# A change to a kernel

A Trainium2 kernel in raw Bass. Each change is traced through the code before it is run; then its result is given, and at the end why.

## The inputs

From the reference program:

~~~python
kernel_name = 'mk_adj_resnorm_d2_adj_r2_edbdba'
_drawn_inputs = setup_inputs
def setup_inputs(seed: int=0):
    np.random.seed(seed)
    _w = jnp.asarray
    def _rec_inputs():
        import jax
        import jax.numpy as jnp
        _gk = jax.random.key(seed)
        x = -0.0005207 + 1.001 * jax.random.normal(jax.random.fold_in(_gk, 1), (8192, 128), jnp.float32)
        _a = jax.random.bernoulli(jax.random.fold_in(_gk, 2), 0.000488281, (8192, 8192))
        _a = jnp.logical_or(_a, jnp.swapaxes(_a, -1, -2))
        _a = jnp.logical_or(_a, jnp.eye(8192, dtype=bool))
        adj = _a.astype(jnp.int32)
        return (x, adj)
    x, adj = _rec_inputs()
    def _L0_gnn_setup():
        import jax, jax.numpy as jnp
        import numpy as np
        ALPHA = 0.2
        MASK_VAL = -9000000000000000.0
        key = jax.random.key(seed)
        k1, k2, k3, k4 = jax.random.split(key, 4)
        N, Fin, Fout = (4096, 128, 128)
        h = jax.random.normal(k1, (N, Fin), dtype=jnp.float32)
        adj = jax.random.randint(k2, (N, N), 0, 2, dtype=jnp.int32)
        W = jax.random.normal(k3, (Fin, Fout), dtype=jnp.float32) * 0.06
        a = jax.random.normal(k4, (2 * Fout, 1), dtype=jnp.float32) * 0.06
        return {'h': h, 'adj': adj, 'W': W, 'a': a}
    _L0_gnn_all = _L0_gnn_setup()
    _L0_gnn_in = {k: v for k, v in _L0_gnn_all.items() if k in ('W', 'a')}
    del _L0_gnn_all
    def _L1_gnn_setup():
        import jax, jax.numpy as jnp
        import numpy as np
        N = 8192
        F_IN = 128
        F_OUT = 128
        key = jax.random.key(seed)
        k1, k2, k3 = jax.random.split(key, 3)
        x = jax.random.normal(k1, (N, F_IN), dtype=jnp.float32)
        adj = jax.random.randint(k2, (N, N), 0, 2, dtype=jnp.int32)
        stdv = np.sqrt(6.0 / (2 * F_IN + F_OUT)).astype(np.float32)
        weight = jax.random.uniform(k3, (2 * F_IN, F_OUT), dtype=jnp.float32, minval=-stdv, maxval=stdv)
        bias = jnp.zeros((F_OUT,), dtype=jnp.float32)
        return {'x': x, 'adj': adj, 'weight': weight, 'bias': bias}
    _L1_gnn_all = _L1_gnn_setup()
    _L1_gnn_in = {k: v for k, v in _L1_gnn_all.items() if k in ('weight', 'bias')}
    del _L1_gnn_all
    return {'x': x, 'adj': adj, 'L0_gnn_W': _L0_gnn_in['W'], 'L0_gnn_a': _L0_gnn_in['a'], 'L1_gnn_weight': _L1_gnn_in['weight'], 'L1_gnn_bias': _L1_gnn_in['bias']}
def setup_inputs(seed=0):
    import zlib
    import numpy as np
    out = dict(_drawn_inputs(seed))
    spreads = {'L1_gnn_bias': (0.0, 0.1)}
    factors = {}
    for name, (base, spread) in spreads.items():
        noise = np.random.default_rng([zlib.crc32(name.encode()), seed]).standard_normal(out[name].shape)
        drawn = base * np.exp(spread * noise) if base else spread * noise
        out[name] = jnp.asarray(drawn.astype(out[name].dtype))
    for name, factor in factors.items():
        out[name] = (out[name] * factor).astype(out[name].dtype)
    return out
~~~

## The kernel

This version passes the check below. Parts that the changes do not touch are left out, as marked.

~~~python
from contextlib import ExitStack
import concourse.bass as bass
from concourse import mybir
ALU = mybir.AluOpType
ACT = mybir.ActivationFunctionType
AX = mybir.AxisListType
F32 = mybir.dt.float32
BF16 = mybir.dt.bfloat16
F16 = mybir.dt.float16
F8 = mybir.dt.float8e4
U16 = mybir.dt.uint16
I32 = mybir.dt.int32
P = 128
BITS = 16
WPT = P // BITS
TPG = 2
GROUP = TPG * P
WPG = TPG * WPT
UNIT = 16
HALF = 8
MASK_SLOTS = 4
BIG = 2.0 ** 80
X_SCALE = 2.0 ** 11
E_SCALE = 2.0 ** 14
F8_ONE = 2.0 ** -9
ADJ_SLOTS = 2
RING_1 = 4
EPS = 1e-5
ALPHA = 0.2
def adj_resnorm_kernel(nc, x, adj, w0, a0, w1, b1, consts, out):
    N, F = x.shape
    NG = N // GROUP
    NJ = N // P
    UPG = NJ // UNIT
    FD = F + 1
    ROW = 2 * FD
    XB = 4
    NX = NJ // XB
    COLS = UNIT * P
    WPU = UNIT * WPG
    s_dram = nc.dram_tensor("s_rows", [NJ, P], F32, kind="Internal").ap()
    x1_dram = nc.dram_tensor("x1_rows", [N, F], F32, kind="Internal").ap()
    parts_dram = nc.dram_tensor("x1_parts", [N, ROW], F16, kind="Internal").ap()
    ctx = ExitStack()
    with ctx:
        def sb(name, shape, dt):
            return ctx.enter_context(nc.sbuf_tensor(name, shape, dt))
        def sem(name):
            return ctx.enter_context(nc.semaphore(name))
        words = sb("words", [P, NG, NJ * WPG], U16)
        factors = sb("factors", [P, 2, NJ, ROW], F16)
# ... lines 52 to 58 left out
        one = sb("one", [P, 24], F32)
# ... lines 60 to 65 left out
        rows_y = sb("rows_y", [P, TPG, F], F32)
        parts = sb("parts", [P, TPG, ROW], F16)
        stats = sb("stats", [P, TPG, 6], F32)
        mv = sb("mv", [P, TPG, 2], F32)
        wh_top = sb("wh_top", [P, NX], F32)
        ident = consts_sb[:, 0:P]
        s_col, t_col, t_big, e_col, f_col, u_col, v_col, y_col, uy_col, vy_col, e_den, f_den = \
            (cols[:, k, :] for k in range(12))
        t_max, t_top, wh_max, wh_one, neg_t, neg_ft, inv_wh, scale_e, ones, sum_x = (one[:, k:k + 1] for k in range(10))
        minus_half, inv_den, flag, var_eps, rstd = (one[:, k:k + 2] for k in range(10, 20, 2))
        nd = row_sums[:, :, 0:FD]
        hidden = row_sums[:, :, 0:F]
        exp_in = part_sums[:, :, 0:F]
        wh = words[:, NG // 2:, :].rearrange("p g w -> p (g w)").bitcast(F32)[:, 0:NJ * F]\
            .rearrange("p (j f) -> p j f", f=F)
        early = words[:, 2:NG // 2, :].rearrange("p g w -> p (g w)").bitcast(F32)
        sizes, at, early_of = dict(product=2 * UNIT * F, x_in=2 * XB * F, x_t=2 * XB * F, wq=F + 2, w_turn=P, a_sb=2,
                                   s_turn=P, sum_xb=P), 0, {}
        for name, size in sizes.items():
            early_of[name] = early[:, at:at + size]
            at += size
        product = early_of["product"].rearrange("p (k j f) -> p k j f", k=2, f=F)
        x_in = early_of["x_in"].rearrange("p (k j f) -> p k j f", k=2, f=F)
        x_t = early_of["x_t"].rearrange("p (k n) -> p k n", k=2)
        wq, w_turn, a_sb, s_turn, sum_xb = (early_of[n] for n in ("wq", "w_turn", "a_sb", "s_turn", "sum_xb"))
        ring_1 = adj_ring[:, :, :, :].rearrange("p s t c -> p (s t c)").bitcast(BF16)\
            .rearrange("p (s j r) -> p s j r", s=RING_1, j=UNIT)
        turned = pos_ring[:, 0, :, :].rearrange("p j r -> p (j r)").bitcast(F32)[:, 0:2 * TPG * P]
        acc = [ctx.enter_context(nc.psum_tensor(f"acc{k}", [P, 512], F32)) for k in range(2 * TPG)]
        pack_ps = [ctx.enter_context(nc.psum_tensor(f"pack_ps{k}", [P, 512], F32)) for k in range(2)]
        turn_ps = [ctx.enter_context(nc.psum_tensor(f"turn_ps{k}", [P, 512], F32)) for k in range(2)]
        consts_in, w0_in, a0_in, w1_in, bias_in = (sem(n) for n in "consts_in w0_in a0_in w1_in bias_in".split())
        x_in_sem = [sem("x_in0"), sem("x_in1")]
        adj_in = [sem("adj_in0"), sem("adj_in1")]
        s_row_in = [sem("s_row_in0"), sem("s_row_in1")]
        rows_in, rows1_in = sem("rows_in"), sem("rows1_in")
        parts_in = [sem(f"parts_in{k}") for k in range(NJ // HALF)]
        s_out, x1_out, parts_out, y_out = (sem(n) for n in "s_out x1_out parts_out y_out".split())
        pack_w_ok, ones_ok, half_ok, tail_ok = (sem(n) for n in "pack_w_ok ones_ok half_ok tail_ok".split())
        w_turned, w_turn_ok, wa_made, wa_ok = (sem(n) for n in "w_turned w_turn_ok wa_made wa_ok".split())
        x_turned, x_t_ok, wh_made, wh_ok, top_ok = (sem(n) for n in "x_turned x_t_ok wh_made wh_ok top_ok".split())
        s_turned, s_turn_ok, sum_x_ok, sum_xb_ok = (sem(n) for n in "s_turned s_turn_ok sum_x_ok sum_xb_ok".split())
# ... lines 108 to 111 left out
        ef_ok, product_ok, high_ok, factors_ok = (sem(n) for n in "ef_ok product_ok high_ok factors_ok".split())
        packed, words_ok, unpacked = (sem(n) for n in "packed words_ok unpacked".split())
        score_ok, pos_ok, mask_ok, mask_used, acc_done = (sem(n) for n in "score_ok pos_ok mask_ok mask_used acc_done".split())
        pos_copied, neg_added, nd_ok, flag_ok, full_ok, inv_den_ok, hidden_ok, exp_in_ok, exp_ok, elu_ok = (
            sem(n) for n in "pos_copied neg_added nd_ok flag_ok full_ok inv_den_ok hidden_ok exp_in_ok exp_ok elu_ok".split())
        y_ok, stats_ok, mv_ok, var_ok, rstd_ok, x1_ok, high_part, low_part = (
            sem(n) for n in "y_ok stats_ok mv_ok var_ok rstd_ok x1_ok high_part low_part".split())
        mask1_ok, mask1_used, acc1_done, copied1, nd1_ok, inv1_ok, mean1_ok, turned1, turned1_ok, proj1_ok, xb1_ok = (
            sem(n) for n in ("mask1_ok mask1_used acc1_done copied1 nd1_ok inv1_ok mean1_ok turned1 turned1_ok "
                             "proj1_ok xb1_ok").split())
        y1_ok, stats1_ok, mv1_ok, var1_ok, rstd1_ok, out_ok = (
            sem(n) for n in "y1_ok stats1_ok mv1_ok var1_ok rstd1_ok out_ok".split())
        x_tiles = x.rearrange("(j p) f -> p j f", p=P)
# ... lines 125 to 133 left out
        def _(sp):
            def load_adj(g, c):
                sp.wait_ge(packed, UPG * g + c + 1)
                for t in range(TPG):
                    sp.dma_start(adj_ring[:, c % ADJ_SLOTS, t, :],
                                 adj_tiles[g, t, :, :, c * COLS:(c + 1) * COLS])\
                        .then_inc(adj_in[c % ADJ_SLOTS], 16)
            def load_s(g, slot):
                sp.dma_start(s_row[:, slot, :], s_rows[g, :].partition_broadcast(P)).then_inc(s_row_in[slot], 16)
            def store_x1(g):
                sp.wait_ge(x1_ok, TPG * (g + 1))
                sp.dma_start(x1_rows[g], rows_y[:, :, :]).then_inc(x1_out, 16)
                sp.wait_ge(low_part, g + 1)
                sp.dma_start(parts_rows[g], parts[:, :, :]).then_inc(parts_out, 16)
            def load_x(g, first=False):
                if not first:
                    sp.wait_ge(y_ok, g)
                sp.dma_start(rows_x[:, :, :], x_rows[g]).then_inc(rows_in, 16)
            sp.sem_inc(packed, ADJ_SLOTS)
            sp.dma_start(consts_sb[:, :], consts).then_inc(consts_in, 16)
            sp.dma_start(wq[:, 0:F], w0).then_inc(w0_in, 16)
            sp.dma_start(a_sb, a0.rearrange("(k f) o -> f (k o)", k=2), allow_slow_non_contiguous=True).then_inc(a0_in, 16)
            for k in range(2):
                sp.dma_start(x_in[:, k], x_tiles[:, XB * k:XB * (k + 1), :]).then_inc(x_in_sem[k], 16)
            load_adj(0, 0)
            load_adj(0, 1)
            with sp.Fori(1, NX // 2) as n:
                for k in range(2):
                    sp.wait_ge(wh_made, 2 * n + k - 1)
                    sp.dma_start(x_in[:, k], x_tiles[:, bass.ds(2 * XB * n + XB * k, XB), :]).then_inc(x_in_sem[k], 16)
            sp.dma_start(w1_sb[:, :, :], w1.rearrange("(k f) o -> f k o", k=2)).then_inc(w1_in, 16)
            sp.dma_start(bias_row[:, :], b1.partition_broadcast(P)).then_inc(bias_in, 16)
            sp.wait_ge(s_turn_ok, 1)
# ... lines 167 to 173 left out
            def group(g, slot, first=False, adj_next=True, s_next=True):
                if adj_next:
                    for c in range(UPG):
                        load_adj(g + 1, c)
                if not first:
                    store_x1(g - 1)
                    load_x(g)
                if s_next:
                    sp.wait_ge(score_ok, 8 * (g + 1))
                    load_s(g + 2, slot)
# ... lines 184 to 187 left out
            group(NG - 3, 1)
            group(NG - 2, 0, s_next=False)
            group(NG - 1, 1, adj_next=False, s_next=False)
            store_x1(NG - 1)
            sp.wait_ge(mask_used, 8 * NG + MASK_SLOTS)
            for k in range(NJ // HALF):
                if k == NJ // HALF - 1:
                    sp.wait_ge(parts_out, 16 * NG)
                elif k == 0:
                    sp.wait_ge(parts_out, 16 * NG)
                sp.dma_start(factors[:, 0, HALF * k:HALF * (k + 1), :], parts_tiles[:, HALF * k:HALF * (k + 1), :])\
                    .then_inc(parts_in[k], 16)
            sp.wait_ge(x1_out, 16 * NG)
            def rows_1(g):
                sp.dma_start(rows_x[:, :, :], x1_rows[g]).then_inc(rows1_in, 16)
            def store_1(g):
                sp.wait_ge(out_ok, TPG * (g + 1))
                sp.dma_start(out_rows[g], rows_y[:, :, :]).then_inc(y_out, 16)
# ... lines 206 to 214 left out
        def _(pool):
            pool.memset(minus_half, -0.5).then_inc(half_ok, 1)
            pool.wait_ge(t_top_ok, 1)
            pool.partition_all_reduce(t_max, t_top, P, bass.bass_isa.ReduceOp.max).then_inc(t_max_ok, 1)
            pool.wait_ge(wh_one_ok, 1)
            pool.partition_all_reduce(wh_max, wh_one, P, bass.bass_isa.ReduceOp.max).then_inc(wh_max_ok, 1)
            def inverse_deviation(n, mv_sem, var_sem, rstd_sem):
                pool.wait_ge(half_ok, 1)
                pool.wait_ge(mv_sem, n)
                pool.tensor_scalar(var_eps, mv[:, :, 1], EPS, None, ALU.add).then_inc(var_sem, TPG)
                pool.wait_ge(var_sem, n)
                pool.tensor_tensor(rstd, var_eps, minus_half, ALU.pow).then_inc(rstd_sem, 1)
            with pool.Fori(TPG, TPG * NG + 1, TPG) as n:
                inverse_deviation(n, mv_ok, var_ok, rstd_ok)
            with pool.Fori(TPG, TPG * NG + 1, TPG) as n:
                inverse_deviation(n, mv1_ok, var1_ok, rstd1_ok)
        @block.scalar
        def _(act):
            act.wait_ge(consts_in, 16)
            act.activation(pack_w[:, :], consts_sb[:, P:P + WPT], ACT.Copy).then_inc(pack_w_ok, 1)
            act.wait_ge(w_turned, 1)
            act.activation(w_turn, turn_ps[0][:, 0:P], ACT.Copy).then_inc(w_turn_ok, 1)
            act.wait_ge(wa_made, 1)
            act.activation(wq[:, F:F + 2], turn_ps[1][:, 0:2], ACT.Copy).then_inc(wa_ok, 1)
            def copy_turned(n, first=False):
                for k in range(2):
                    act.wait_ge(x_turned, 2 * n + k + 1)
                    if not first:
                        act.wait_ge(wh_made, 2 * n + k - 1)
                    act.activation(x_t[:, k, :], turn_ps[k][:, :], ACT.Copy).then_inc(x_t_ok, 1)
            copy_turned(0, True)
            with act.Fori(1, NX // 2) as n:
                copy_turned(n)
            act.wait_ge(s_turned, 1)
            act.activation(s_turn[0:NJ, :], turn_ps[0][0:NJ, 0:P], ACT.Copy).then_inc(s_turn_ok, 1)
            act.activation(sum_x, pack_ps[0][:, 0:1], ACT.Copy).then_inc(sum_x_ok, 1)
            act.wait_ge(neg_ok, 2)
            act.activation(e_col, t_col, ACT.Exp, bias=neg_t).then_inc(exp_cols_ok, 1)
            act.activation(f_col, t_col, ACT.Exp, bias=neg_ft, scale=ALPHA).then_inc(exp_cols_ok, 1)
            act.wait_ge(uy_ok, 2)
            act.activation(u_col, uy_col, ACT.Exp).then_inc(exp_cols_ok, 1)
            act.activation(v_col, vy_col, ACT.Exp).then_inc(exp_cols_ok, 1)
            act.wait_ge(t_big_ok, 1)
            def scores(g, slot, h):
                act.wait_ge(mask_used, 8 * g + h + 1)
                for j in range(HALF):
                    a = act.activation(pos_ring[:, h % MASK_SLOTS, j, :], s_row[:, slot, :], ACT.Relu,
                                       bias=t_big[:, h * HALF + j:h * HALF + j + 1], scale=BIG)
                a.then_inc(score_ok, 1)
            def copy_positive(g, first=False):
                if not first:
                    act.wait_ge(elu_ok, g)
                for b in range(TPG):
                    act.wait_ge(acc_done, 3 * g + 2 * b + 1)
                    act.activation(part_sums[:, b, :], acc[2 * b][:, 0:ROW], ACT.Copy,
                                   scale=u_col[:, bass.ds(TPG * g + b, 1)]).then_inc(pos_copied, 1)
            def exponential(g):
                act.wait_ge(exp_in_ok, g + 1)
                act.activation(exp_in, exp_in, ACT.Exp).then_inc(exp_ok, 1)
            def high_parts(g, first=False):
                act.wait_ge(x1_ok, TPG * (g + 1))
                if first:
                    act.wait_ge(tail_ok, 2)
                else:
                    act.wait_ge(parts_out, 16 * g)
                act.activation(parts[:, :, 0:F], rows_y[:, :, :], ACT.Copy, scale=X_SCALE).then_inc(high_part, 1)
            def group(g, slot, loads, first=False, second=False):
                act.wait_ge(s_row_in[slot], 16 * loads)
                for h in range(8):
                    scores(g, slot, h)
                    if h == 2 and not first:
                        copy_positive(g - 1, second)
                    if h == 4 and not first:
                        exponential(g - 1)
                    if h == 7 and not first:
                        high_parts(g - 1, second)
            act.wait_ge(s_row_in[0], 16)
            for c in range(UPG):
# ... lines 293 to 295 left out
                        .then_inc(high_ok, 1)
                for h in (2 * c, 2 * c + 1):
                    scores(0, 0, h)
            group(1, 1, 1, second=True)
            with act.Fori(1, NG // 2) as n:
                group(2 * n, 0, n + 1)
                group(2 * n + 1, 1, n + 1)
            copy_positive(NG - 1)
            exponential(NG - 1)
            high_parts(NG - 1)
            def copy_sums(g, first=False):
                if first:
                    act.wait_ge(elu_ok, NG)
                else:
                    act.wait_ge(nd1_ok, g)
                act.wait_ge(acc1_done, g + 1)
                act.activation(part_sums[:, 0, :], acc[0][:, 0:ROW], ACT.Copy).then_inc(copied1, 1)
                act.wait_ge(mask1_used, UPG * (g + 1) + RING_1)
                act.activation(part_sums[:, 1, :], acc[1][:, 0:ROW], ACT.Copy).then_inc(copied1, 1)
            def copy_turned_1(g, first=False):
                act.wait_ge(turned1, g + 1)
                if not first:
                    act.wait_ge(proj1_ok, g)
                act.activation(turned, turn_ps[0][:, :], ACT.Copy).then_inc(turned1_ok, 1)
# ... lines 320 to 325 left out
        def _(pe):
# ... lines 327 to 329 left out
            pe.wait_ge(w0_in, 16)
            pe.transpose(turn_ps[0][:, 0:P], wq[:, 0:F], ident).then_inc(w_turned, 1)
            pe.wait_ge(w_turn_ok, 1)
            pe.wait_ge(a0_in, 16)
            pe.matmul(turn_ps[1][:, 0:2], w_turn, a_sb, start=True, stop=True).then_inc(wa_made, 1)
            pe.wait_ge(wa_ok, 1)
            pe.wait_ge(ones_ok, 1)
            def wh_step(n, first=False, last=False):
                for k in range(2):
                    pe.wait_ge(x_in_sem[k], 16 * (n + 1))
                    if not first:
                        pe.wait_ge(x_t_ok, 2 * n + k - 1)
                    for j in range(XB):
                        m = pe.transpose(turn_ps[k][:, j * P:(j + 1) * P], x_in[:, k, j, :], ident)
                    m.then_inc(x_turned, 1)
                for k in range(2):
                    pe.wait_ge(x_t_ok, 2 * n + k + 1)
                    if not first:
                        pe.wait_ge(wh_ok, 2 * n + k - 1)
                    for j in range(XB):
                        pe.matmul(pack_ps[0][:, 0:1], x_in[:, k, j, :], ones, start=(first and k == 0 and j == 0),
                                  stop=(last and k == 1 and j == XB - 1))
                    for j in range(XB):
                        o = (j % 2) * (F + 2)
                        m = pe.matmul(acc[2 * k + j // 2][:, o:o + F + 2], x_t[:, k, j * P:(j + 1) * P], wq,
                                      start=True, stop=True)
                    m.then_inc(wh_made, 1)
            wh_step(0, first=True)
            with pe.Fori(1, NX // 2 - 1) as n:
                wh_step(n)
            wh_step(NX // 2 - 1, last=True)
            pe.wait_ge(wh_ok, NX)
            pe.transpose(turn_ps[0][0:NJ, 0:P], s_col, ident).then_inc(s_turned, 1)
            pe.wait_ge(pack_w_ok, 1)
            pe.wait_ge(sum_x_ok, 1)
            def packable(g, c, first=False):
                pe.wait_ge(adj_in[c % ADJ_SLOTS], 32 * (UPG // ADJ_SLOTS * g + c // ADJ_SLOTS + 1))
                if not first:
                    pe.wait_ge(words_ok, UPG * g + c - 1)
            def pack(c):
                for j in range(UNIT):
                    for t in range(TPG):
                        o = (j * TPG + t) * WPT
                        low_bytes = adj_ring[:, c % ADJ_SLOTS, t, j * P:(j + 1) * P].bitcast(F8)\
                            .rearrange("p (c b) -> p c b", b=4)[:, :, 0]
                        m = pe.matmul(pack_ps[c % 2][:, o:o + WPT], low_bytes, pack_w[:, :], start=True, stop=True)
                m.then_inc(packed, 1)
# ... lines 377 to 396 left out
            def group(g, first=False, last=False):
                for c in range(UPG):
                    for h in (2 * c, 2 * c + 1):
                        if first and h % 2 == 0:
                            pe.wait_ge(factors_ok, 2 * (c + 1))
                        if h % 2 and not last:
                            packable(g + 1, c)
                        multiply(g, h, first)
                    if not last:
                        pack(c)
# ... lines 407 to 411 left out
            def multiply_1(g, c, first=False):
                pe.wait_ge(mask1_ok, UPG * g + c + 1)
                for b in range(TPG):
                    if c == 0 and not first:
                        pe.wait_ge(copied1, TPG * (g - 1) + b + 1)
                    for j in range(UNIT):
                        jj = c * UNIT + j
                        if first and b == 0 and j % HALF == 0:
                            pe.wait_ge(parts_in[jj // HALF], 16)
                        m = pe.matmul(acc[b][:, 0:ROW], ring_1[:, c, j, b * P:(b + 1) * P], factors[:, 0, jj, :],
                                      start=(jj == 0), stop=(jj == NJ - 1))
                    if c == UPG - 1 and b == 0:
                        m.then_inc(acc1_done, 1)
                m.then_inc(mask1_used, 1)
            def turn_rows(g, first=False):
                pe.wait_ge(mean1_ok, TPG * (g + 1))
                pe.wait_ge(rows1_in, 16 * (g + 1))
                if not first:
                    pe.wait_ge(turned1_ok, g)
                for k, rows in enumerate((hidden, rows_x)):
                    for b in range(TPG):
                        m = pe.transpose(turn_ps[0][:, (TPG * k + b) * P:(TPG * k + b + 1) * P], rows[:, b, :], ident)
                m.then_inc(turned1, 1)
            def project(g, first=False):
                pe.wait_ge(turned1_ok, g + 1)
                if not first:
                    pe.wait_ge(y1_ok, g)
                for b in range(TPG):
                    for k in range(2):
                        m = pe.matmul(turn_ps[1][:, b * F:(b + 1) * F],
                                      turned[:, (TPG * k + b) * P:(TPG * k + b + 1) * P], w1_sb[:, k, :],
                                      start=(k == 0), stop=(k == 1))
                m.then_inc(proj1_ok, 1)
            def group_1(g, first=False, second=False):
                for c in range(UPG):
                    multiply_1(g, c, first)
                    if c == 0 and not first:
                        turn_rows(g - 1, second)
                    if c == 1 and not first:
                        project(g - 1, second)
# ... lines 452 to 459 left out
        def _(dve):
# ... lines 461 to 464 left out
            def copy_wh(n, k):
                dve.wait_ge(wh_made, 2 * n + k + 1)
                for half in range(2):
                    bank = acc[2 * k + half][:, 0:2 * (F + 2)].rearrange("p (j f) -> p j f", j=2)
                    j0 = 2 * XB * n + XB * k + 2 * half
                    dve.tensor_copy(wh[:, bass.ds(j0, 2), :], bank[:, :, 0:F])
                    d = dve.tensor_copy(cols[:, 0:2, bass.ds(j0, 2)], bank[:, :, F:F + 2].rearrange("p j k -> p k j"))
                d.then_inc(wh_ok, 1)
                dve.wait_ge(wh_ok, 2 * n + k + 1)
                dve.tensor_reduce(wh_top[:, bass.ds(2 * n + k, 1)], wh[:, bass.ds(2 * XB * n + XB * k, XB), :], AX.XY,
                                  ALU.max, apply_absolute_value=True).then_inc(top_ok, 1)
            with dve.Fori(0, NX // 2) as n:
                for k in range(2):
                    copy_wh(n, k)
            dve.tensor_reduce(t_top, t_col, AX.X, ALU.max).then_inc(t_top_ok, 1)
            dve.wait_ge(top_ok, NX)
            dve.tensor_reduce(wh_one, wh_top[:, :], AX.X, ALU.max).then_inc(wh_one_ok, 1)
            dve.tensor_scalar(t_big, t_col, BIG, None, ALU.mult).then_inc(t_big_ok, 1)
            dve.wait_ge(sum_x_ok, 1)
            dve.tensor_scalar(sum_xb, ident, 0.0, sum_x, ALU.mult, ALU.add).then_inc(sum_xb_ok, 1)
            dve.wait_ge(t_max_ok, 1)
            dve.tensor_scalar(neg_t, t_max, -1.0, None, ALU.mult).then_inc(neg_ok, 1)
            dve.tensor_scalar(neg_ft, t_max, -ALPHA, None, ALU.mult).then_inc(neg_ok, 1)
            dve.tensor_scalar(y_col, s_col, t_max, None, ALU.add).then_inc(y_ok_col, 1)
            dve.wait_ge(y_ok_col, 1)
            dve.tensor_scalar(uy_col, y_col, 1.0 - ALPHA, 0.0, ALU.mult, ALU.min).then_inc(uy_ok, 1)
# ... lines 491 to 499 left out
            for k, (col, den) in enumerate(((e_col, e_den), (f_col, f_den))):
                dve.tensor_scalar(den, col, E_SCALE, None, ALU.mult).then_inc(den_ok, 1)
                dve.wait_ge(den_ok, k + 1)
                dve.tensor_copy(factors[:, k, :, F], den).then_inc(den_hi_ok, 1)
                dve.wait_ge(den_hi_ok, 2 * k + 1)
                dve.tensor_tensor(factors[:, k, :, ROW - 1], den, factors[:, k, :, F], ALU.subtract)\
                    .then_inc(den_hi_ok, 1)
                dve.tensor_scalar(col, col, scale_e, None, ALU.mult).then_inc(ef_ok, 1)
            def copy_words(g, c):
                dve.wait_ge(packed, UPG * g + c + 1 + ADJ_SLOTS)
                dve.tensor_copy(words[:, g, c * WPU:(c + 1) * WPU], pack_ps[c % 2][:, 0:WPU]).then_inc(words_ok, 1)
            copy_words(0, 0)
            copy_words(0, 1)
            dve.wait_ge(mean_made, 1)
            dve.tensor_scalar(mean_row[:, 0:F], turn_ps[1][:, 0:F], 1.0 / N, inv_wh, ALU.mult, ALU.mult)\
                .then_inc(mean_ok, 1)
            def unpack(g, c, ring, slot):
                src = words[:, g, c * WPU:(c + 1) * WPU].rearrange("p (j w) -> p j w", j=UNIT)
                dst = ring[:, slot, :, :].bitcast(U16)
                for k in range(BITS):
                    to = dst[:, :, k * WPG:(k + 1) * WPG]
                    if k < 14:
                        d = dve.tensor_scalar(to, src, 14 - k, 0x4000, ALU.logical_shift_left, ALU.bitwise_and)
                    else:
                        d = dve.tensor_scalar(to, src, k - 14, 0x4000, ALU.logical_shift_right, ALU.bitwise_and)
                return d
            def masks(g, c, words_count):
                dve.wait_ge(mask_used, 8 * g + 2 * c + 2)
                dve.wait_ge(words_ok, words_count)
                unpack(g, c, neg_ring, c % 2).then_inc(unpacked, 1)
                dve.wait_ge(unpacked, UPG * g + c + 1)
                halves = [(8 * g + 2 * c + k, (2 * c + k) % MASK_SLOTS, neg_ring[:, c % 2, k * HALF:(k + 1) * HALF, :])
                          for k in range(2)]
                for m, slot, neg in halves:
                    dve.wait_ge(score_ok, m + 1)
                    dve.tensor_tensor(pos_ring[:, slot, :, :], pos_ring[:, slot, :, :], neg, ALU.min)\
                        .then_inc(pos_ok, 1)
                for m, slot, neg in halves:
                    dve.wait_ge(pos_ok, m + 1)
                    dve.tensor_tensor(neg, neg, pos_ring[:, slot, :, :], ALU.subtract).then_inc(mask_ok, 1)
            def split_factors(c):
                js = slice(c * UNIT, (c + 1) * UNIT)
                for k, col in enumerate((e_col, f_col)):
                    if c:
                        dve.wait_ge(factors_ok, 2 * c - 1 + k)
                    dve.tensor_tensor(product[:, k, :, :], wh[:, js, :],
                                      col[:, js].unsqueeze(2).to_broadcast([P, UNIT, F]), ALU.mult)\
                        .then_inc(product_ok, 1)
                for k in range(2):
                    dve.wait_ge(high_ok, 2 * c + k + 1)
                    dve.tensor_tensor(factors[:, k, js, FD:FD + F], product[:, k, :, :], factors[:, k, js, 0:F],
                                      ALU.subtract).then_inc(factors_ok, 1)
            def finish_sums(g):
                for b in range(TPG):
                    dve.wait_ge(pos_copied, TPG * g + b + 1)
                    if b == 0:
                        dve.wait_ge(acc_done, 3 * g + 2)
                    else:
                        dve.wait_ge(mask_used, 8 * (g + 1) + MASK_SLOTS)
                    dve.scalar_tensor_tensor(out=row_sums[:, b, :], in0=acc[2 * b + 1][:, 0:ROW],
                                             scalar=v_col[:, bass.ds(TPG * g + b, 1)], in1=part_sums[:, b, :],
                                             op0=ALU.mult, op1=ALU.add).then_inc(neg_added, 1)
                dve.wait_ge(neg_added, TPG * (g + 1))
                dve.tensor_tensor(nd, nd, row_sums[:, :, FD:ROW], ALU.add).then_inc(nd_ok, 1)
                dve.wait_ge(nd_ok, g + 1)
                dve.tensor_scalar(flag, row_sums[:, :, F], 0.0, None, ALU.is_equal).then_inc(flag_ok, 1)
                dve.wait_ge(flag_ok, g + 1)
                for b in range(TPG):
                    dve.scalar_tensor_tensor(out=nd[:, b, :], in0=mean_row[:, :], scalar=flag[:, b:b + 1],
                                             in1=nd[:, b, :], op0=ALU.mult, op1=ALU.add).then_inc(full_ok, 1)
                dve.wait_ge(full_ok, TPG * (g + 1))
                dve.reciprocal(inv_den, row_sums[:, :, F]).then_inc(inv_den_ok, 1)
                dve.wait_ge(inv_den_ok, g + 1)
                for b in range(TPG):
                    dve.tensor_scalar(hidden[:, b, :], hidden[:, b, :], inv_den[:, b:b + 1], wh_one,
                                      ALU.mult, ALU.mult).then_inc(hidden_ok, 1)
                dve.wait_ge(hidden_ok, TPG * (g + 1))
                dve.tensor_scalar(exp_in, hidden, 0.0, None, ALU.min).then_inc(exp_in_ok, 1)
            def residual(g, first=False):
                dve.wait_ge(exp_ok, g + 1)
                dve.scalar_tensor_tensor(out=hidden, in0=hidden, scalar=0.0, in1=exp_in, op0=ALU.max, op1=ALU.add)\
                    .then_inc(elu_ok, 1)
                dve.wait_ge(elu_ok, g + 1)
                dve.wait_ge(rows_in, 16 * (g + 1))
                if not first:
                    dve.wait_ge(x1_out, 16 * g)
                dve.scalar_tensor_tensor(out=rows_y[:, :, :], in0=hidden, scalar=-1.0, in1=rows_x[:, :, :],
                                         op0=ALU.add, op1=ALU.add).then_inc(y_ok, 1)
                dve.wait_ge(y_ok, g + 1)
                statistics(g, stats_ok, mv_ok)
            def statistics(g, stats_sem, mv_sem):
                for b in range(TPG):
                    dve.bn_stats(stats[:, b, :], rows_y[:, b, :]).then_inc(stats_sem, 1)
                dve.wait_ge(ones_ok, 1)
                dve.wait_ge(stats_sem, TPG * (g + 1))
                for b in range(TPG):
                    dve.bn_aggr(mv[:, b, :], stats[:, b, :]).then_inc(mv_sem, 1)
            def normalise(g, rstd_sem, done):
                dve.wait_ge(rstd_sem, g + 1)
                for b in range(TPG):
                    dve.tensor_scalar(rows_y[:, b, :], rows_y[:, b, :], mv[:, b, 0:1], rstd[:, b:b + 1],
                                      ALU.subtract, ALU.mult).then_inc(done, 1)
            def low_parts(g):
                dve.wait_ge(high_part, g + 1)
                dve.scalar_tensor_tensor(out=parts[:, :, FD:FD + F], in0=rows_y[:, :, :], scalar=X_SCALE,
                                         in1=parts[:, :, 0:F], op0=ALU.mult, op1=ALU.subtract).then_inc(low_part, 1)
            def group(g, last=False, second=False):
                for c in range(UPG):
                    masks(g, c, UPG * g + c + 1)
                    if not (last and c >= 2):
                        copy_words(g + c // 2 if c >= 2 else g, (c + 2) % UPG)
                    if c == 0:
                        finish_sums(g - 1)
                    elif c == 1:
                        residual(g - 1, second)
                    elif c == 2:
                        normalise(g - 1, rstd_ok, x1_ok)
                    else:
                        low_parts(g - 1)
            dve.wait_ge(ef_ok, 2)
            for c in range(UPG):
                split_factors(c)
                masks(0, c, c + 1)
                copy_words(c // 2, (c + 2) % UPG)
            dve.wait_ge(exp_cols_ok, 4)
            dve.wait_ge(mean_ok, 1)
            dve.wait_ge(one_row_ok, 1)
# ... lines 627 to 630 left out
            def masks_1(g, c):
                dve.wait_ge(mask1_used, UPG * g + c + 1)
                unpack(g, c, ring_1, c).then_inc(mask1_ok, 1)
# ... lines 634 to 657 left out
            def finish_layer_0():
                finish_sums(NG - 1)
                residual(NG - 1)
                normalise(NG - 1, rstd_ok, x1_ok)
                low_parts(NG - 1)
            finish_layer_0()
            for c in range(UPG):
                masks_1(0, c)
            dve.wait_ge(bias_in, 16)
            dve.wait_ge(x1_out, 16 * NG)
            def group_1(g, first=False):
                for c in range(UPG - 1):
                    masks_1(g, c)
                means_1(g - 1, first)
                masks_1(g, UPG - 1)
                output_1(g - 1, first)
# ... lines 674 to 678 left out
def kernel(x, adj, L0_gnn_W, L0_gnn_a, L1_gnn_weight, L1_gnn_bias):
# ... lines 680 to 689 left out
    for name, a in (("x", x), ("adj", adj), ("w0", L0_gnn_W), ("a0", L0_gnn_a), ("w1", L1_gnn_weight),
# ... lines 691 to 693 left out
        args.append(nc.dram_tensor(f"in_{name}", a.shape, _mybir.dt.from_np(a.dtype), kind="ExternalInput").ap())
    args.append(nc.dram_tensor("out_0", x.shape, _mybir.dt.float32, kind="ExternalOutput").ap())
# ... lines 696 to 699 left out
~~~

## The check

Each version is built for the chip and then run in the instruction-level simulator with its race detector on. The run must end, and the outputs must be finite and agree with the reference within bounds. A version can fail by a data race, a semaphore race, a deadlock, NaN or inf, wrong values, a read of memory that it has not written, or a refusal by the build. The simulator fills memory that was never written with NaN and refuses most reads of bytes that still belong to an earlier tile. The race detector takes semaphore waits and drains, with what follows from them, as order. Queue order serves between TensorE's matmuls and transposes, except in the row-tile case below; on another engine it does not order a compute instruction's write after an earlier compute instruction's read, whatever the distance. It also counts as data races, when nothing orders them, two engines on one PSUM bank and 32-partition quadrant, reads included; two matmuls from different row tiles of one tiling mode into one bank and quadrant; and two Pool instructions in which different Q7 cores both read or both write the same 16 partitions, the cores being counted from each operand's start partition. A wait on an engine's compute instruction covers its earlier compute instructions. Most reads of SBUF or PSUM bytes last written under another tensor's name are refused, padding included.

## Change 1, to the kernel above

~~~diff
--- before.py
+++ after.py
@@ -36,6 +36,7 @@
     ROW = 2 * FD
     XB = 4
     NX = NJ // XB
+    X_SLOTS = 4
     COLS = UNIT * P
     WPU = UNIT * WPG
     s_dram = nc.dram_tensor("s_rows", [NJ, P], F32, kind="Internal").ap()
@@ -68,24 +69,26 @@
         stats = sb("stats", [P, TPG, 6], F32)
         mv = sb("mv", [P, TPG, 2], F32)
         wh_top = sb("wh_top", [P, NX], F32)
+        x_sums = sb("x_sums", [P, NX], F32)
         ident = consts_sb[:, 0:P]
         s_col, t_col, t_big, e_col, f_col, u_col, v_col, y_col, uy_col, vy_col, e_den, f_den = \
             (cols[:, k, :] for k in range(12))
         t_max, t_top, wh_max, wh_one, neg_t, neg_ft, inv_wh, scale_e, ones, sum_x = (one[:, k:k + 1] for k in range(10))
-        minus_half, inv_den, flag, var_eps, rstd = (one[:, k:k + 2] for k in range(10, 20, 2))
+        minus_half, inv_den, flag, var_eps, rstd, minus_mean, shift = (one[:, k:k + 2] for k in range(10, 24, 2))
         nd = row_sums[:, :, 0:FD]
         hidden = row_sums[:, :, 0:F]
         exp_in = part_sums[:, :, 0:F]
         wh = words[:, NG // 2:, :].rearrange("p g w -> p (g w)").bitcast(F32)[:, 0:NJ * F]\
             .rearrange("p (j f) -> p j f", f=F)
         early = words[:, 2:NG // 2, :].rearrange("p g w -> p (g w)").bitcast(F32)
-        sizes, at, early_of = dict(product=2 * UNIT * F, x_in=2 * XB * F, x_t=2 * XB * F, wq=F + 2, w_turn=P, a_sb=2,
+        sizes, at, early_of = dict(product=2 * UNIT * F, x_t=2 * XB * F, wq=F + 2, w_turn=P, a_sb=2,
                                    s_turn=P, sum_xb=P), 0, {}
         for name, size in sizes.items():
             early_of[name] = early[:, at:at + size]
             at += size
         product = early_of["product"].rearrange("p (k j f) -> p k j f", k=2, f=F)
-        x_in = early_of["x_in"].rearrange("p (k j f) -> p k j f", k=2, f=F)
+        x_in = factors[:, 1, :, :].rearrange("p j r -> p (j r)").bitcast(F32)[:, 0:X_SLOTS * XB * F]\
+            .rearrange("p (k j f) -> p k j f", k=X_SLOTS, f=F)
         x_t = early_of["x_t"].rearrange("p (k n) -> p k n", k=2)
         wq, w_turn, a_sb, s_turn, sum_xb = (early_of[n] for n in ("wq", "w_turn", "a_sb", "s_turn", "sum_xb"))
         ring_1 = adj_ring[:, :, :, :].rearrange("p s t c -> p (s t c)").bitcast(BF16)\
@@ -95,7 +98,7 @@
         pack_ps = [ctx.enter_context(nc.psum_tensor(f"pack_ps{k}", [P, 512], F32)) for k in range(2)]
         turn_ps = [ctx.enter_context(nc.psum_tensor(f"turn_ps{k}", [P, 512], F32)) for k in range(2)]
         consts_in, w0_in, a0_in, w1_in, bias_in = (sem(n) for n in "consts_in w0_in a0_in w1_in bias_in".split())
-        x_in_sem = [sem("x_in0"), sem("x_in1")]
+        x_in_sem = [sem(f"x_in{k}") for k in range(X_SLOTS)]
         adj_in = [sem("adj_in0"), sem("adj_in1")]
         s_row_in = [sem("s_row_in0"), sem("s_row_in1")]
         rows_in, rows1_in = sem("rows_in"), sem("rows1_in")
@@ -114,8 +117,8 @@
         score_ok, pos_ok, mask_ok, mask_used, acc_done = (sem(n) for n in "score_ok pos_ok mask_ok mask_used acc_done".split())
         pos_copied, neg_added, nd_ok, flag_ok, full_ok, inv_den_ok, hidden_ok, exp_in_ok, exp_ok, elu_ok = (
             sem(n) for n in "pos_copied neg_added nd_ok flag_ok full_ok inv_den_ok hidden_ok exp_in_ok exp_ok elu_ok".split())
-        y_ok, stats_ok, mv_ok, var_ok, rstd_ok, x1_ok, high_part, low_part = (
-            sem(n) for n in "y_ok stats_ok mv_ok var_ok rstd_ok x1_ok high_part low_part".split())
+        y_ok, stats_ok, mv_ok, var_ok, rstd_ok, minus_ok, shift_ok, x1_ok, high_part, low_part = (
+            sem(n) for n in "y_ok stats_ok mv_ok var_ok rstd_ok minus_ok shift_ok x1_ok high_part low_part".split())
         mask1_ok, mask1_used, acc1_done, copied1, nd1_ok, inv1_ok, mean1_ok, turned1, turned1_ok, proj1_ok, xb1_ok = (
             sem(n) for n in ("mask1_ok mask1_used acc1_done copied1 nd1_ok inv1_ok mean1_ok turned1 turned1_ok "
                              "proj1_ok xb1_ok").split())
@@ -153,14 +156,15 @@
             sp.dma_start(consts_sb[:, :], consts).then_inc(consts_in, 16)
             sp.dma_start(wq[:, 0:F], w0).then_inc(w0_in, 16)
             sp.dma_start(a_sb, a0.rearrange("(k f) o -> f (k o)", k=2), allow_slow_non_contiguous=True).then_inc(a0_in, 16)
-            for k in range(2):
+            for k in range(X_SLOTS):
                 sp.dma_start(x_in[:, k], x_tiles[:, XB * k:XB * (k + 1), :]).then_inc(x_in_sem[k], 16)
             load_adj(0, 0)
             load_adj(0, 1)
-            with sp.Fori(1, NX // 2) as n:
-                for k in range(2):
-                    sp.wait_ge(wh_made, 2 * n + k - 1)
-                    sp.dma_start(x_in[:, k], x_tiles[:, bass.ds(2 * XB * n + XB * k, XB), :]).then_inc(x_in_sem[k], 16)
+            with sp.Fori(1, NX // X_SLOTS) as n:
+                for k in range(X_SLOTS):
+                    sp.wait_ge(x_turned, X_SLOTS * (n - 1) + k + 1)
+                    sp.dma_start(x_in[:, k], x_tiles[:, bass.ds(XB * (X_SLOTS * n + k), XB), :])\
+                        .then_inc(x_in_sem[k], 16)
             sp.dma_start(w1_sb[:, :, :], w1.rearrange("(k f) o -> f k o", k=2)).then_inc(w1_in, 16)
             sp.dma_start(bias_row[:, :], b1.partition_broadcast(P)).then_inc(bias_in, 16)
             sp.wait_ge(s_turn_ok, 1)
@@ -188,12 +192,11 @@
             group(NG - 3, 1)
             group(NG - 2, 0, s_next=False)
             group(NG - 1, 1, adj_next=False, s_next=False)
-            store_x1(NG - 1)
             sp.wait_ge(mask_used, 8 * NG + MASK_SLOTS)
+            sp.wait_ge(parts_out, 16 * (NG - 1))
             for k in range(NJ // HALF):
                 if k == NJ // HALF - 1:
-                    sp.wait_ge(parts_out, 16 * NG)
-                elif k == 0:
+                    store_x1(NG - 1)
                     sp.wait_ge(parts_out, 16 * NG)
                 sp.dma_start(factors[:, 0, HALF * k:HALF * (k + 1), :], parts_tiles[:, HALF * k:HALF * (k + 1), :])\
                     .then_inc(parts_in[k], 16)
@@ -223,9 +226,13 @@
                 pool.wait_ge(mv_sem, n)
                 pool.tensor_scalar(var_eps, mv[:, :, 1], EPS, None, ALU.add).then_inc(var_sem, TPG)
                 pool.wait_ge(var_sem, n)
-                pool.tensor_tensor(rstd, var_eps, minus_half, ALU.pow).then_inc(rstd_sem, 1)
+                pool.tensor_tensor(rstd, var_eps, minus_half, ALU.pow).then_inc(rstd_sem, TPG)
             with pool.Fori(TPG, TPG * NG + 1, TPG) as n:
                 inverse_deviation(n, mv_ok, var_ok, rstd_ok)
+                pool.tensor_scalar(minus_mean, mv[:, :, 0], -1.0, None, ALU.mult).then_inc(minus_ok, TPG)
+                pool.wait_ge(minus_ok, n)
+                pool.wait_ge(rstd_ok, n)
+                pool.tensor_tensor(shift, minus_mean, rstd, ALU.mult).then_inc(shift_ok, TPG)
             with pool.Fori(TPG, TPG * NG + 1, TPG) as n:
                 inverse_deviation(n, mv1_ok, var1_ok, rstd1_ok)
         @block.scalar
@@ -241,13 +248,19 @@
                     act.wait_ge(x_turned, 2 * n + k + 1)
                     if not first:
                         act.wait_ge(wh_made, 2 * n + k - 1)
-                    act.activation(x_t[:, k, :], turn_ps[k][:, :], ACT.Copy).then_inc(x_t_ok, 1)
+                    act.activation(x_t[:, k, :], turn_ps[k][:, :], ACT.Copy,
+                                   accum_out=x_sums[:, bass.ds(2 * n + k, 1)]).then_inc(x_t_ok, 1)
+            def copy_words(g, c):
+                act.wait_ge(packed, UPG * g + c + 1 + ADJ_SLOTS)
+                act.activation(words[:, g, c * WPU:(c + 1) * WPU], pack_ps[c % 2][:, 0:WPU], ACT.Copy)\
+                    .then_inc(words_ok, 1)
             copy_turned(0, True)
             with act.Fori(1, NX // 2) as n:
                 copy_turned(n)
             act.wait_ge(s_turned, 1)
             act.activation(s_turn[0:NJ, :], turn_ps[0][0:NJ, 0:P], ACT.Copy).then_inc(s_turn_ok, 1)
-            act.activation(sum_x, pack_ps[0][:, 0:1], ACT.Copy).then_inc(sum_x_ok, 1)
+            copy_words(0, 0)
+            copy_words(0, 1)
             act.wait_ge(neg_ok, 2)
             act.activation(e_col, t_col, ACT.Exp, bias=neg_t).then_inc(exp_cols_ok, 1)
             act.activation(f_col, t_col, ACT.Exp, bias=neg_ft, scale=ALPHA).then_inc(exp_cols_ok, 1)
@@ -278,15 +291,29 @@
                 else:
                     act.wait_ge(parts_out, 16 * g)
                 act.activation(parts[:, :, 0:F], rows_y[:, :, :], ACT.Copy, scale=X_SCALE).then_inc(high_part, 1)
-            def group(g, slot, loads, first=False, second=False):
+            def next_words(g, c, last=False):
+                if not (last and c >= 2):
+                    copy_words(g + c // 2, (c + 2) % UPG)
+            def normalise(g, first=False):
+                act.wait_ge(shift_ok, TPG * (g + 1))
+                if not first:
+                    act.wait_ge(low_part, g)
+                for b in range(TPG):
+                    act.activation(rows_y[:, b, :], rows_y[:, b, :], ACT.Identity, bias=shift[:, b:b + 1],
+                                   scale=rstd[:, b:b + 1]).then_inc(x1_ok, 1)
+            def group(g, slot, loads, second=False, last=False):
                 act.wait_ge(s_row_in[slot], 16 * loads)
                 for h in range(8):
                     scores(g, slot, h)
-                    if h == 2 and not first:
+                    if h % 2:
+                        next_words(g, h // 2, last)
+                    if h == 2:
                         copy_positive(g - 1, second)
-                    if h == 4 and not first:
+                    if h == 4:
                         exponential(g - 1)
-                    if h == 7 and not first:
+                    if h == 6:
+                        normalise(g - 1, second)
+                    if h == 7:
                         high_parts(g - 1, second)
             act.wait_ge(s_row_in[0], 16)
             for c in range(UPG):
@@ -296,12 +323,17 @@
                         .then_inc(high_ok, 1)
                 for h in (2 * c, 2 * c + 1):
                     scores(0, 0, h)
+                next_words(0, c)
+            act.wait_ge(factors_ok, 2 * UPG)
             group(1, 1, 1, second=True)
-            with act.Fori(1, NG // 2) as n:
+            with act.Fori(1, NG // 2 - 1) as n:
                 group(2 * n, 0, n + 1)
                 group(2 * n + 1, 1, n + 1)
+            group(NG - 2, 0, NG // 2)
+            group(NG - 1, 1, NG // 2, last=True)
             copy_positive(NG - 1)
             exponential(NG - 1)
+            normalise(NG - 1)
             high_parts(NG - 1)
             def copy_sums(g, first=False):
                 if first:
@@ -334,34 +366,37 @@
             pe.matmul(turn_ps[1][:, 0:2], w_turn, a_sb, start=True, stop=True).then_inc(wa_made, 1)
             pe.wait_ge(wa_ok, 1)
             pe.wait_ge(ones_ok, 1)
-            def wh_step(n, first=False, last=False):
-                for k in range(2):
-                    pe.wait_ge(x_in_sem[k], 16 * (n + 1))
-                    if not first:
-                        pe.wait_ge(x_t_ok, 2 * n + k - 1)
-                    for j in range(XB):
-                        m = pe.transpose(turn_ps[k][:, j * P:(j + 1) * P], x_in[:, k, j, :], ident)
-                    m.then_inc(x_turned, 1)
-                for k in range(2):
-                    pe.wait_ge(x_t_ok, 2 * n + k + 1)
-                    if not first:
-                        pe.wait_ge(wh_ok, 2 * n + k - 1)
-                    for j in range(XB):
-                        pe.matmul(pack_ps[0][:, 0:1], x_in[:, k, j, :], ones, start=(first and k == 0 and j == 0),
-                                  stop=(last and k == 1 and j == XB - 1))
-                    for j in range(XB):
-                        o = (j % 2) * (F + 2)
-                        m = pe.matmul(acc[2 * k + j // 2][:, o:o + F + 2], x_t[:, k, j * P:(j + 1) * P], wq,
-                                      start=True, stop=True)
-                    m.then_inc(wh_made, 1)
-            wh_step(0, first=True)
-            with pe.Fori(1, NX // 2 - 1) as n:
-                wh_step(n)
-            wh_step(NX // 2 - 1, last=True)
+            def turn_x(n, k, first=False):
+                pe.wait_ge(x_in_sem[k], 16 * (n + 1))
+                if not first:
+                    pe.wait_ge(x_t_ok, X_SLOTS * n + k - 1)
+                for j in range(XB):
+                    m = pe.transpose(turn_ps[k % 2][:, j * P:(j + 1) * P], x_in[:, k, j, :], ident)
+                m.then_inc(x_turned, 1)
+            def make_wh(n, k, first=False):
+                pe.wait_ge(x_t_ok, X_SLOTS * n + k + 1)
+                if not first:
+                    pe.wait_ge(wh_ok, X_SLOTS * n + k - 1)
+                for j in range(XB):
+                    o = (j % 2) * (F + 2)
+                    m = pe.matmul(acc[2 * (k % 2) + j // 2][:, o:o + F + 2], x_t[:, k % 2, j * P:(j + 1) * P], wq,
+                                  start=True, stop=True)
+                m.then_inc(wh_made, 1)
+            def wh_steps(n, first=False, last=False):
+                for k in range(X_SLOTS):
+                    if k + 1 < X_SLOTS:
+                        turn_x(n, k + 1, first and k == 0)
+                    elif not last:
+                        turn_x(n + 1, 0)
+                    make_wh(n, k, first and k < 2)
+            turn_x(0, 0, True)
+            wh_steps(0, first=True)
+            with pe.Fori(1, NX // X_SLOTS - 1) as n:
+                wh_steps(n)
+            wh_steps(NX // X_SLOTS - 1, last=True)
             pe.wait_ge(wh_ok, NX)
             pe.transpose(turn_ps[0][0:NJ, 0:P], s_col, ident).then_inc(s_turned, 1)
             pe.wait_ge(pack_w_ok, 1)
-            pe.wait_ge(sum_x_ok, 1)
             def packable(g, c, first=False):
                 pe.wait_ge(adj_in[c % ADJ_SLOTS], 32 * (UPG // ADJ_SLOTS * g + c // ADJ_SLOTS + 1))
                 if not first:
@@ -480,6 +515,8 @@
             dve.wait_ge(top_ok, NX)
             dve.tensor_reduce(wh_one, wh_top[:, :], AX.X, ALU.max).then_inc(wh_one_ok, 1)
             dve.tensor_scalar(t_big, t_col, BIG, None, ALU.mult).then_inc(t_big_ok, 1)
+            dve.wait_ge(x_t_ok, NX)
+            dve.tensor_reduce(sum_x, x_sums[:, :], AX.X, ALU.add).then_inc(sum_x_ok, 1)
             dve.wait_ge(sum_x_ok, 1)
             dve.tensor_scalar(sum_xb, ident, 0.0, sum_x, ALU.mult, ALU.add).then_inc(sum_xb_ok, 1)
             dve.wait_ge(t_max_ok, 1)
@@ -505,11 +542,6 @@
                 dve.tensor_tensor(factors[:, k, :, ROW - 1], den, factors[:, k, :, F], ALU.subtract)\
                     .then_inc(den_hi_ok, 1)
                 dve.tensor_scalar(col, col, scale_e, None, ALU.mult).then_inc(ef_ok, 1)
-            def copy_words(g, c):
-                dve.wait_ge(packed, UPG * g + c + 1 + ADJ_SLOTS)
-                dve.tensor_copy(words[:, g, c * WPU:(c + 1) * WPU], pack_ps[c % 2][:, 0:WPU]).then_inc(words_ok, 1)
-            copy_words(0, 0)
-            copy_words(0, 1)
             dve.wait_ge(mean_made, 1)
             dve.tensor_scalar(mean_row[:, 0:F], turn_ps[1][:, 0:F], 1.0 / N, inv_wh, ALU.mult, ALU.mult)\
                 .then_inc(mean_ok, 1)
@@ -595,7 +627,7 @@
                 for b in range(TPG):
                     dve.bn_aggr(mv[:, b, :], stats[:, b, :]).then_inc(mv_sem, 1)
             def normalise(g, rstd_sem, done):
-                dve.wait_ge(rstd_sem, g + 1)
+                dve.wait_ge(rstd_sem, TPG * (g + 1))
                 for b in range(TPG):
                     dve.tensor_scalar(rows_y[:, b, :], rows_y[:, b, :], mv[:, b, 0:1], rstd[:, b:b + 1],
                                       ALU.subtract, ALU.mult).then_inc(done, 1)
@@ -606,21 +638,16 @@
             def group(g, last=False, second=False):
                 for c in range(UPG):
                     masks(g, c, UPG * g + c + 1)
-                    if not (last and c >= 2):
-                        copy_words(g + c // 2 if c >= 2 else g, (c + 2) % UPG)
                     if c == 0:
                         finish_sums(g - 1)
                     elif c == 1:
                         residual(g - 1, second)
-                    elif c == 2:
-                        normalise(g - 1, rstd_ok, x1_ok)
-                    else:
+                    elif c == 3:
                         low_parts(g - 1)
             dve.wait_ge(ef_ok, 2)
             for c in range(UPG):
                 split_factors(c)
                 masks(0, c, c + 1)
-                copy_words(c // 2, (c + 2) % UPG)
             dve.wait_ge(exp_cols_ok, 4)
             dve.wait_ge(mean_ok, 1)
             dve.wait_ge(one_row_ok, 1)
@@ -658,11 +685,10 @@
             def finish_layer_0():
                 finish_sums(NG - 1)
                 residual(NG - 1)
-                normalise(NG - 1, rstd_ok, x1_ok)
                 low_parts(NG - 1)
-            finish_layer_0()
             for c in range(UPG):
                 masks_1(0, c)
+            finish_layer_0()
             dve.wait_ge(bias_in, 16)
             dve.wait_ge(x1_out, 16 * NG)
             def group_1(g, first=False):
~~~

### Trace

1. Hunks in order.
 - `X_SLOTS = 4`; new tile `x_sums` [P, 16]; `one` split as far as `minus_mean` (columns 20:22) and `shift` (22:24).
 - `x_in` leaves `words` for `factors[:, 1]`, with four slots and semaphores. New `minus_ok`, `shift_ok`.
 - SP: x loads wait on `x_turned`; `store_x1(NG - 1)` moves into the parts loop.
 - Pool: `rstd_sem` counts by 2; new `minus_mean`, `shift`.
 - ACT: `accum_out`, `copy_words`, `normalise`, a wait on `factors_ok`.
 - PE: `turn_x`/`make_wh` on `turn_ps`, `acc`; the ones matmul and its wait go.
 - DVE: reduces `x_sums`, loses `copy_words` and layer 0's `normalise`; `masks_1(0, c)` precedes `finish_layer_0()`.

2. Constants: NJ=64, NG=32, UPG=4, NX=16, ROW=258. `x_in` takes 4·4·128 fp32 = 8192 bytes of the 64·258·2 = 33024 in `factors[:, 1]`. It is the same tensor name, and DMA writes it before PE reads it. `early` now uses 4096+1024+130+128+2+128+128 = 5636 of 7168 fp32. The last column of `shift` is 23 of 24. All fit.

3. Can a load overwrite an x slot in use? The load of (n,k) waits `x_turned` ≥ 4(n-1)+k+1, exactly the transpose count through (n-1,k). n=1,k=0 waits 1; n=3,k=3 waits 12. No other reader remains, because the ones matmul is gone. Later DVE writes to `factors[:, 1]` follow `wh_made` 16, after every transpose. Closed.

4. PE pipeline, block i=4n+k. `turn_x` waits `x_t_ok` ≥ i-1, so ACT has copied block i-2 from that `turn_ps`. `make_wh` waits `x_t_ok` ≥ i+1 and, from i=2, `wh_ok` ≥ i-1, so DVE has emptied the two `acc` banks. ACT waits `wh_made` ≥ i-1 before rewriting `x_t`. Trips: turn 0, turn 1, make 0, turn 2, make 1; middle: turn 8, make 7; end: turn 15, make 14, make 15. Each wait points to an earlier block, so there is no cycle. `turn_ps[0]` and `[1]` were freed through `w_turn_ok` and `wa_ok`.

5. Is the new sum right? `turn_ps[k]` holds features on partitions and 512 rows of x along the free axis. Its accumulator output is a feature sum, in columns 0..15. DVE waits `x_t_ok` 16 and reduces all 16 columns. It then waits `sum_x_ok` before reading `sum_x`, as the Trainium skill's VectorE page requires even on one engine. Values agree with the former sum.

6. `copy_words` on ACT: PSUM fp32 to SBUF uint16 is a read and a write ACT may perform, and word values below 2^16 are exact in fp32. Unit u waits `packed` ≥ u+3, which includes the initial 2. In group g, after h=2c+1, ACT copies unit 4g+c+2. Its pack follows multiply 8g+2c-3, whose score ACT has already issued. PE's `packable(g+1,c)` needs `words_ok` ≥ 4g+c+3, which that copy gives. The last copy is unit 127, and `masks(31,3)` waits 128. No cycle there.

7. Can ACT overwrite `product` or `wh`? Group 0 copies reach only words groups 0 and 1. Groups 2..9 hold `product`, and `wh` starts at 16. `act.wait_ge(factors_ok, 2 * UPG)` requires 8, the last low-part subtraction, before `group(1)`. `s_turn` sits near group 12, after `s_out` and the row loads. Closed.

8. `normalise` on ACT: `shift_ok` ≥ 2(g+1) follows `minus_ok` and `rstd_ok` at n=2(g+1). The value rstd·y − mean·rstd equals the former formula. `bn_stats` finished before `mv_ok`. The next `residual(g+1)` waits `x1_out` 16(g+1), whose store waited `x1_ok` 2(g+1). Thus `rows_y`, `mv`, `rstd`, `minus_mean` and `shift` are rewritten only after ACT's `normalise`. DVE `normalise` waits TPG(g+1), matching layer 1's increment of 2. The call inside `output_1` is left out.

9. Order inside a group: ACT's h=2 copy needs the previous group's multiplies; h=4 follows `masks(g,0)` and `finish_sums`; `normalise` at h=6 follows `residual`, issued by DVE before `masks(g,2)`. `low_parts` at c=3 waits for h=7's `high_part`. All can advance.

10. Tail on SP: k=0..6 read groups 0..27, stored under `parts_out` 16·31 with exactly 31 stores issued. k=7 stores group 31, waits 16·32, then loads. The store needs `low_part` 32; DVE reaches it because `masks_1(0, 0..3)` need only the initial four credits. There is no cycle and no ambiguous count.

11. `ring_1` aliases `adj_ring`. Do early masks race with packs? DVE's `words_ok` 128 descends from ACT's `packed` 130, after PE's last pack. Ordered.

12. Does PE overwrite `acc[0]`/`acc[1]` before group 31's sums are read? `multiply_1(0,0)` waits `mask1_ok` ≥ 1, now signalled before `finish_sums(31)`, and `parts_in[0]`, which follows `mask_used` 260 and `parts_out` 496. None covers `copy_positive(31)` or DVE's read of `acc[1]`. A wait on `neg_added` ≥ 64 ahead of `group_1(0)` would cover both. PE's top-level lines between layer 0's groups and layer 1's calls are left out, so this wait can be neither confirmed nor excluded.

13. Everything else closes by count. The riskiest access is layer 1's first write to `acc[1]`; no printed line closes it, and it would be a data race if the left-out top-level lines hold no `neg_added` wait. The reordering and the split parts wait are otherwise consistent, so the forecast leans narrowly to a pass, with a data race as the main alternative.

Verdict before the run: it passes the check (chance of passing: 60 in 100).

### Result

The version failed with a data race.

~~~text
PsumBankConflict: PSUM bank conflict (core 0): PE WRITE(acc0) and the earlier Activation READ(acc0) both use PSUM bank 0, partitions 0-31, and nothing orders them: the earlier instruction is Activation instruction #2395 and engine PE is only synchronized with Activation instructions through #2394.
Prior Instruction I-1249 : ACT Activation wait:S[acc_done]>=94 out=[dt.float32@part_sums_set:[[516, 128], [1, 258]]] in=[dt.float32@acc0_set:[[512, 128], [1, 258]], 0, dt.float32@cols_set+382:[[768, 128], [1, 1]], 0] func=ActivationFunctionType.Copy  update:S[pos_copied]++1
Current Instruction I-2744 :  PE Matmult wait:S[parts_in0]>=16 out=[dt.float32@acc0_set:[[512, 128], [1, 258]]] in=[dt.float16@factors_set:[[33024, 128], [1, 258]], dt.bfloat16@adj_ring_set:[[16384, 128], [1, 128]]] start_tensor_calc=True stop_tensor_calc=False tile_size=(128, 128) tile_position=(0, 0) 
~~~

## Trying a fix

Step 12 found this: the ACT read with `acc_done` >= 94 is `copy_positive(31)`, b=0, from `acc0`; the PE write is the first `multiply_1(0, 0)`. The first layer-1 matmul must wait for `neg_added` 64, which also protects DVE's read of `acc[1]`.

~~~diff
--- before.py
+++ after.py
@@ -446,4 +446,6 @@
             group(NG - 1, last=True)
             def multiply_1(g, c, first=False):
+                if first and c == 0:
+                    pe.wait_ge(neg_added, TPG * NG)
                 pe.wait_ge(mask1_ok, UPG * g + c + 1)
                 for b in range(TPG):
~~~

DVE raises `neg_added` to 64 only after `pos_copied` 64 and its own reads of `acc[1]` and `acc[3]`, so one wait orders both reads before PE's write. `finish_sums(31)` needs only finished layer-0 multiplies and the four `masks_1(0, c)`, which run on the initial credits, so no cycle appears. The count is the final one. The remaining risk is a second fault in layer 1, likely small, since most of its lines are unchanged. Chance of passing: 88 in 100.

The patched version passed the check.

The run confirms that the wait cures the fault; the patched version was not run on a chip. "must wait for `neg_added` 64" asks too much: `pos_copied` 63 frees `acc[0]`, `neg_added` 63 `acc[1]`. The surplus holds PE's first layer-1 matmuls into `acc[0]` until DVE has issued its four `masks_1(0, c)` and finished both `neg_added` sums of group 31. "needs only" omits ACT: `finish_sums(31)` also waits for its `pos_copied` copies. The initial credits rest on a left-out line.

## Why change 1 failed

The version before the change had two protections here. `finish_layer_0()` preceded `masks_1(0, c)`, so `mask1_ok` followed `finish_sums(31)` and its `pos_copied` waits. `store_x1(NG - 1)` and its `low_part` 32 also preceded the first parts load. The change removed both.

The deciding rule agrees with the Trainium skill's PSUM page: a TensorE write and a ScalarE read on one bank and quadrant at once raise `PSUM_COLLISION`, and nothing stalls them. A chip is exposed: an overlap collides, and an early write replaces the sum before it is copied. How often is not run.

The trace in hindsight. Step 12 found the place. Step 13 then let left-out PE lines carry a pass, assuming that a covering wait might stand there.

The printed evidence pointed the other way. The diff adds no PE wait at this boundary, while it moves `finish_layer_0()` and the last `store_x1`. In `multiply_1`, `if c == 0 and not first` gives an accumulator guard only to later groups, so the first group had relied on the order that the change removed.

Step 13 also ranked `acc[1]` as riskiest, but `acc[0]` is written first, in the b=0 pass, and is the bank reported. The exposure of `acc[1]` was real by the printed lines, though no message shows it; the patched version guards it too. Step 4's "Each wait points to an earlier block" is false as worded: `make_wh` for block i waits `x_t_ok` ≥ i+1, which is the copy of block i itself. That copy needs `turn_x` of block i and, from block 2 on, `make_wh` of block i-2, both of which PE issues before it, so there is still no cycle. The recounted `packed` 130 and `mask_used` 260 hold.

To carry over. When a change starts the next phase's masks or loads before the previous phase is finished, list every PSUM bank and quadrant that the phase's first matmuls write and find the wait, direct or through another engine's waits, that puts them after each other engine's last access to it, especially where a `first` flag skips the guard.
